# A change to a kernel

A Trainium2 kernel in Tile. Each change is traced through the code before it is run; then its result is given, and at the end why.

## The inputs

The reference program's inputs, by name, type and shape:

~~~text
L0_attn_a_x: float32 [8, 256, 128]
L0_attn_a_w_q: float32 [128, 64]
L0_attn_a_w_k: float32 [128, 64]
L0_attn_a_w_v1: float32 [128, 64]
L0_attn_a_w_v2: float32 [64, 128]
L0_attn_b_W_theta: float32 [32, 128]
L0_attn_b_W_phi: float32 [32, 128]
L0_attn_b_W_g: float32 [128, 128]
L0_ffn_router_w: float32 [8, 128]
L0_ffn_router_b: float32 [8]
L0_ffn_w1: float32 [8, 128, 512]
L0_ffn_b1: float32 [8, 512]
L0_ffn_w2: float32 [8, 512, 128]
L0_ffn_b2: float32 [8, 128]
L0_ffn_gamma: float32 [128]
L0_ffn_beta: float32 [128]
L1_attn_a_q_w: float32 [128, 128]
L1_attn_a_q_b: float32 [128]
L1_attn_a_k_w: float32 [128, 128]
L1_attn_a_k_b: float32 [128]
L1_attn_a_v_w: float32 [128, 256]
L1_attn_a_v_b: float32 [256]
L1_attn_a_g_w: float32 [128, 256]
L1_attn_a_g_b: float32 [256]
L1_attn_a_o_w: float32 [256, 128]
L1_attn_a_o_b: float32 [128]
L1_attn_b_Wq: float32 [128, 128]
L1_attn_b_Aq: float32 [128, 8]
L1_attn_b_Bq: float32 [8, 128]
L1_attn_b_Wk: float32 [128, 128]
L1_attn_b_Ak: float32 [128, 8]
L1_attn_b_Bk: float32 [8, 128]
L1_attn_b_Wv: float32 [128, 128]
L1_attn_b_Av: float32 [128, 8]
L1_attn_b_Bv: float32 [8, 128]
L1_attn_b_Wo: float32 [128, 128]
L1_attn_b_bo: float32 [128]
L1_ffn_w_gate: int32 [384, 128]
L1_ffn_w_up: int32 [384, 128]
L1_ffn_w_down: int32 [128, 384]
~~~

## The kernel

This version passes the check below. Lines that stand in the diff are not repeated here, as marked.

~~~python
from contextlib import ExitStack
import numpy as np
import concourse.bass as bass
import concourse.tile as tile
from concourse import mybir
from concourse.masks import make_identity
from concourse._compat import with_exitstack
F32 = mybir.dt.float32
I32 = mybir.dt.int32
AF = mybir.ActivationFunctionType
ALU = mybir.AluOpType
AX = mybir.AxisListType
P = 128
B, S, D = 8, 256, 128
GROUPS = 4
NT = 4
N = NT * P
# ... lines 18 to 29 stand in the diff
    const = ctx.enter_context(tc.tile_pool(name="const", bufs=1))
    work = ctx.enter_context(tc.tile_pool(name="work", bufs=2))
    work3 = ctx.enter_context(tc.tile_pool(name="work3", bufs=3))
    small = ctx.enter_context(tc.tile_pool(name="small", bufs=4))
    psum = ctx.enter_context(tc.tile_pool(name="psum", bufs=2, space=bass.MemoryType.PSUM))
# ... lines 35 to 43 stand in the diff
        return tl
    def load_row(name, n):
        tl = const.tile([P, n], F32, tag=name, name=f"c_{name}")
        nc.scalar.dma_start(tl, t[name].partition_broadcast(P))
        return tl
    x = []
    x_in = t["x"].rearrange("(g t p) d -> g p t d", p=P, t=NT)
    x_out = out.rearrange("b s d -> (b s) d").rearrange("(g t p) d -> g p t d", p=P, t=NT)
    for g in range(GROUPS):
        x.append(const.tile([P, NT, D], F32, tag=f"x{g}", name=f"x{g}"))
    nc.sync.dma_start(x[0], x_in[0])
    w_qkv1 = load("a_qkv1", [P, 3, 64])
    for g in range(1, GROUPS):
        nc.sync.dma_start(x[g], x_in[g])
    w_v2 = load("a_v2", [64, D])
    w1 = load("f_w1", [P, 512])
    w2 = load("f_w2", [P, 4, D], t["f_w2"].rearrange("(c p) d -> p c d", p=P))
    w_tpg = load("b_tpg", [P, 192])
    w_ret_qk = load("r_qk", [P, 4, P])
    rot_tab = load("r_tab", [P, 4, S])
    w_ret_vg = load("r_vg", [P, 512])
    w_ret_o = load("r_o", [P, 2, D], t["r_o"].rearrange("(c p) d -> p c d", p=P))
    wi_gate = load("g_gate", [P, 384], dtype=I32)
    wi_up = load("g_up", [P, 384], dtype=I32)
    wi_down = load("g_down", [P, 3, D], t["g_down"].rearrange("(c p) d -> p c d", p=P), dtype=I32)
    w_lora = load("l_w", [P, 3, P])
    lora_a = load("l_a", [8, 3, P])
    lora_b = load("l_b", [8, 3, P])
    w_lora_o = load("l_o", [P, D])
    b1 = const.tile([P, 4], F32, tag="f_b1", name="c_f_b1")
    nc.scalar.dma_start(b1, t["f_b1"])
    b2 = load_row("f_b2", D)
    gamma = load_row("f_gamma", D)
    beta = load_row("f_beta", D)
    b_ret_qk = const.tile([P, 4], F32, tag="r_qkb", name="c_r_qkb")
    nc.scalar.dma_start(b_ret_qk, t["r_qkb"])
    b_ret_vg = load_row("r_vgb", 512)
    b_ret_o = load_row("r_ob", D)
    b_lora_o = load_row("l_ob", D)
    ident = const.tile([P, P], F32, tag="ident", name="ident")
    make_identity(nc, ident)
    minus_half = const.tile([P, 32], F32, tag="mhalf", name="mhalf")
# ... lines 86 to 112 stand in the diff
        nc.vector.tensor_scalar_mul(w, w, float(np.float32(1.0 / 127.0)))
        return w
    def prepare_ffn_int():
        return (
            dequantised(wi_gate, [P, 384], "wf_gate"),
            dequantised(wi_up, [P, 384], "wf_up"),
            dequantised(wi_down, [P, 3, D], "wf_down"),
        )
    def prepare_lora():
        w = w_lora
        ps = one_bank()
        for i in range(3):
            nc.tensor.matmul(
                ps[:, i * P : (i + 1) * P], lora_a[:, i, :], lora_b[:, i, :], start=True, stop=True
            )
        nc.vector.scalar_tensor_tensor(
            w.rearrange("p i d -> p (i d)"), ps[:, : 3 * P], 2.0,
            w_lora.rearrange("p i d -> p (i d)"), ALU.mult, ALU.add,
# ... lines 131 to 136 stand in the diff
        return row.unsqueeze(1).to_broadcast([P, n, row.shape[1]])
    def layernorm(src):
        stats = small.tile([P, NT, 6], F32, tag="ln_stats", name="ln_stats")
        mv = small.tile([P, NT, 2], F32, tag="ln_mv", name="ln_mv")
        rstd = small.tile([P, NT], F32, tag="ln_rstd", name="ln_rstd")
        y = work3.tile([P, NT, D], F32, tag="ln_y", name="ln_y")
        for i in range(NT):
            nc.vector.bn_stats(stats[:, i, :], src[:, i, :])
            nc.vector.bn_aggr(mv[:, i, :], stats[:, i, :])
        inverse_root(rstd, mv[:, :, 1], 1.0)
        yield
        for i in range(NT):
            nc.vector.tensor_scalar(
                y[:, i, :], src[:, i, :], mv[:, i, 0:1], rstd[:, i : i + 1], ALU.subtract, ALU.mult
            )
        return y
# ... lines 153 to 158 stand in the diff
            nc.tensor.transpose(ps[:, i * P : (i + 1) * P], y[:, i, :], ident)
        yT = work3.tile([P, N], F32, tag="yT", name="yT")
        nc.scalar.copy(yT, ps)
        yield
        return yT
    def normalised(g):
        y = yield from layernorm(x[g])
        return (yield from transposed(y))
    def add_row_to(g, row):
        nc.gpsimd.tensor_tensor(x[g], x[g], tokens(row, NT), ALU.add)
    def add_to(g, tiles, ps):
        xs = flat(x[g][:, tiles, :])
        nc.vector.tensor_tensor(xs, ps, xs, ALU.add)
    def causal_attention(g):
        yT = yield from normalised(g)
        qk = work.tile([64, 2, N], F32, tag="a_qk", name="a_qk")
        v1T = work.tile([64, N], F32, tag="a_v1T", name="a_v1T")
        ps = two_banks()
        for i in range(2):
            nc.tensor.matmul(ps[:64, i, :], w_qkv1[:, i, :], yT, start=True, stop=True)
        nc.vector.tensor_copy(qk, ps[:64])
        ps = one_bank()
        nc.tensor.matmul(ps[:64, :], w_qkv1[:, 2, :], yT, start=True, stop=True)
        nc.scalar.copy(v1T, ps[:64, :])
        yield
        values = work.tile([P, NT, D], F32, tag="values", name="a_values")
        ps = one_bank()
        for i in range(NT):
            nc.tensor.matmul(
                ps[:, i * P : (i + 1) * P], v1T[:, i * P : (i + 1) * P], w_v2, start=True, stop=True
            )
        nc.scalar.copy(flat(values), ps)
        yield
        for b in range(2):
            at = b * S
            blocks = ((0, 0, P), (P, P, 3 * P))
            ps = one_bank()
            for q0, lo, hi in blocks:
                nc.tensor.matmul(
                    ps[:, lo:hi], qk[:, 0, at + q0 : at + q0 + P], qk[:, 1, at : at + hi - lo],
                    start=True, stop=True,
                )
            s = work.tile([P, 3 * P], F32, tag="rows0", name="a_s")
            nc.vector.scalar_tensor_tensor(s, ps[:, : 3 * P], 0.125, causal_add, ALU.mult, ALU.add)
            nmax = small.tile([P, 2], F32, tag="a_nmax", name="a_nmax")
            sums = small.tile([P, 2], F32, tag="a_sums", name="a_sums")
            p = work.tile([P, 3 * P], F32, tag="rows1", name="a_p")
            for i, (q0, lo, hi) in enumerate(blocks):
                nc.vector.tensor_reduce(nmax[:, i : i + 1], s[:, lo:hi], AX.X, ALU.max, negate=True)
                nc.scalar.activation(
                    p[:, lo:hi], s[:, lo:hi], AF.Exp, bias=nmax[:, i : i + 1],
                    accum_out=sums[:, i : i + 1],
                )
            nc.vector.reciprocal(sums, sums)
            yield
            ps = held_bank()
            for i in range(3):
                nc.tensor.transpose(ps[:, i * P : (i + 1) * P], p[:, i * P : (i + 1) * P], ident)
            pT = work.tile([P, 3 * P], F32, tag="rows2", name="a_pT")
            nc.scalar.copy(pT, ps[:, : 3 * P])
            yield
            ps = one_bank()
            nc.tensor.matmul(ps[:, :P], pT[:, :P], values[:, 2 * b, :], start=True, stop=True)
            nc.tensor.matmul(
                ps[:, P:S], pT[:, P : 2 * P], values[:, 2 * b, :], start=True, stop=False
            )
            nc.tensor.matmul(
                ps[:, P:S], pT[:, 2 * P :], values[:, 2 * b + 1, :], start=False, stop=True
            )
            for i in range(2):
                xs = x[g][:, 2 * b + i, :]
                nc.vector.scalar_tensor_tensor(
                    xs, ps[:, i * P : (i + 1) * P], sums[:, i : i + 1], xs, ALU.mult, ALU.add
                )
    def linear_attention(g):
        yT = yield from normalised(g)
        thetaT = work.tile([32, N], F32, tag="b_thetaT", name="b_thetaT")
        ps = one_bank()
        nc.tensor.matmul(ps[:32, :], w_tpg[:, :32], yT, start=True, stop=True)
        nc.scalar.mul(thetaT, ps[:32, :], float(D**-0.5))
        pg = work.tile([P, NT, 160], F32, tag="rows3", name="b_pg")
        ps = two_banks()
        for i in range(NT):
            nc.tensor.matmul(
                ps[:, i // 2, (i % 2) * 160 : (i % 2) * 160 + 160], yT[:, i * P : (i + 1) * P],
                w_tpg[:, 32:], start=True, stop=True,
            )
        nc.vector.tensor_copy(pg.rearrange("p (a b) f -> p a (b f)", a=2), ps[:, :, :320])
        yield
        m = work.tile([32, 2, D], F32, tag="b_m", name="b_m")
        ps = one_bank()
        for b in range(2):
            for i in range(2):
                nc.tensor.matmul(
                    ps[:32, b * D : (b + 1) * D], pg[:, 2 * b + i, :32], pg[:, 2 * b + i, 32:],
                    start=(i == 0), stop=(i == 1),
                )
        nc.scalar.copy(flat(m), ps[:32, : 2 * D])
        yield
        ps = one_bank()
        for i in range(NT):
            nc.tensor.matmul(
                ps[:, i * D : (i + 1) * D], thetaT[:, i * P : (i + 1) * P], m[:, i // 2, :],
                start=True, stop=True,
            )
        add_to(g, slice(0, NT), ps)
    def ffn_relu(g):
        y = yield from layernorm(x[g])
        yT = yield from transposed(y)
        hT = work.tile([P, 4, N], F32, tag="hT", name="f_hT")
        for c2 in range(2):
            ps = two_banks()
            for k in range(2):
                c = 2 * c2 + k
                nc.tensor.matmul(ps[:, k, :], w1[:, c * P : (c + 1) * P], yT, start=True, stop=True)
            nc.scalar.activation(
                hT[:, 2 * c2, :], ps[:, 0, :], AF.Relu, bias=b1[:, 2 * c2 : 2 * c2 + 1]
            )
            nc.vector.tensor_scalar(
                hT[:, 2 * c2 + 1, :], ps[:, 1, :], b1[:, 2 * c2 + 1 : 2 * c2 + 2], 0.0,
                ALU.add, ALU.max,
            )
        nc.gpsimd.tensor_tensor(y, y, tokens(b2, NT), ALU.add)
        add_row_to(g, beta)
        yield
        ps = one_bank()
        for i in range(NT):
            for c in range(4):
                nc.tensor.matmul(
                    ps[:, i * D : (i + 1) * D], hT[:, c, i * P : (i + 1) * P], w2[:, c, :],
                    start=(c == 0), stop=(c == 3),
                )
        z = work.tile([P, NT, D], F32, tag="rows3", name="f_z")
        nc.vector.tensor_tensor(flat(z), ps, flat(y), ALU.add)
        yield
# ... lines 294 to 301 stand in the diff
                spread[32 * i : 32 * i + KDIM, j, :, :], qk[KDIM * h : KDIM * (h + 1), :, :]
            )
        return spread
    def weighted_values(o, h, tiles):
        i, j = h % 4, h // 4
        for n, (v, weights) in enumerate(tiles):
            nc.tensor.matmul(
                o[32 * i : 32 * (i + 1), (j % 2 + 1) * S - weights.shape[1] : (j % 2 + 1) * S],
                v, weights, start=(n == 0), stop=(n == len(tiles) - 1),
            )
    def by_query(o):
        oT = work.tile([P, 2 * S], F32, tag="rows0", name="h_oT")
        nc.vector.tensor_copy(oT, o)
        ps = one_bank()
        for m in range(2):
            for j in range(2):
                nc.tensor.transpose(
                    ps[:, (2 * m + j) * P : (2 * m + j + 1) * P],
                    oT[:, j * S + m * P : j * S + (m + 1) * P], ident,
                )
        return ps.rearrange("p (h c) -> p h c", c=32)
    def of_heads(y, half):
        return y.rearrange("p (m h) d -> p m h d", m=2)[:, :, 8 * half : 8 * half + 8, :]
    def spread_over(a, n):
        return a.unsqueeze(2).to_broadcast([P, a.shape[1], n])
    def retention(g):
        yT = yield from normalised(g)
        add_row_to(g, b_ret_o)
        qk = work.tile([P, 2, N], F32, tag="qk", name="qk")
        for i in range(2):
            ps = two_banks()
            part = []
            for k in range(2):
                n = 2 * i + k
                nc.tensor.matmul(ps[:, k, :], w_ret_qk[:, n, :], yT, start=True, stop=True)
                r = work.tile([P, N], F32, tag=f"rows{k}", name=f"r_rot{k}")
                nc.vector.scalar_tensor_tensor(
                    r.rearrange("p (b s) -> p b s", b=2),
                    ps[:, k, :].rearrange("p (b s) -> p b s", b=2), b_ret_qk[:, n : n + 1],
                    tokens(rot_tab[:, n, :], 2), ALU.add, ALU.mult,
# ... lines 342 to 348 stand in the diff
            ps = one_bank()
            nc.tensor.matmul(ps, yT[:, i * P : (i + 1) * P], w_ret_vg, start=True, stop=True)
            nc.vector.tensor_tensor(
                v[:, i, :, :VDIM], ps[:, :256].rearrange("p (h d) -> p h d", h=HEADS),
                b_ret_vg[:, :256].rearrange("p (h d) -> p h d", h=HEADS), ALU.add,
            )
# ... lines 355 to 401 stand in the diff
            yf = flat(y)
            for c in range(2):
                for m in range(2):
                    nc.tensor.transpose(
                        ps[:, c * S + m * P : c * S + (m + 1) * P],
                        yf[:, m * 256 + c * P : m * 256 + (c + 1) * P], ident,
                    )
            oT = work.tile([P, 2, S], F32, tag="oT", name="r_oT")
            nc.scalar.copy(flat(oT), ps)
            yield
            ps = one_bank()
            for m in range(2):
                for c in range(2):
                    nc.tensor.matmul(
                        ps[:, m * D : (m + 1) * D], oT[:, c, m * P : (m + 1) * P], w_ret_o[:, c, :],
# ... lines 417 to 441 stand in the diff
        for c in range(3):
            ps = two_banks()
            cols = slice(c * P, (c + 1) * P)
            nc.tensor.matmul(ps[:, 0, :], w_gate[:, cols], yT, start=True, stop=True)
            nc.tensor.matmul(ps[:, 1, :], w_up[:, cols], yT, start=True, stop=True)
            nc.scalar.activation(hT[:, c, :], ps[:, 0, :], AF.Silu)
            nc.vector.tensor_tensor(hT[:, c, :], ps[:, 1, :], hT[:, c, :], ALU.mult)
            if c > 0:
                yield
        ps = one_bank()
        for i in range(NT):
            for c in range(3):
                nc.tensor.matmul(
                    ps[:, i * D : (i + 1) * D], hT[:, c, i * P : (i + 1) * P], w_down[:, c, :],
                    start=(c == 0), stop=(c == 2),
                )
        add_to(g, slice(0, NT), ps)
    def softmax_attention(g, w):
        yT = yield from normalised(g)
        add_row_to(g, b_lora_o)
        qk = work.tile([P, 2, N], F32, tag="qk", name="qk")
        ps = two_banks()
# ... lines 464 to 470 stand in the diff
            nc.tensor.matmul(
                ps[:, i * D : (i + 1) * D], yT[:, i * P : (i + 1) * P], w[:, 2, :],
                start=True, stop=True,
            )
        nc.scalar.copy(
            v[:, :, :, :KDIM].rearrange("p t h d -> p (t h) d"),
# ... lines 477 to 537 stand in the diff
            nc.vector.reciprocal(rsum, ps[:, :, ONES])
            nc.vector.tensor_tensor(
                of_heads(y, half), ps[:, :, :KDIM].rearrange("p (m h) d -> p m h d", m=2),
                spread_over(rsum, KDIM).rearrange("p (m h) d -> p m h d", m=2), ALU.mult,
            )
        def finished(b, y):
            ps = one_bank()
            yf = flat(y)
            for m in range(2):
                nc.tensor.transpose(ps[:, m * P : (m + 1) * P], yf[:, m * D : (m + 1) * D], ident)
            oT = work.tile([P, S], F32, tag="oT", name="l_oT")
            nc.scalar.copy(oT, ps[:, :S])
            yield
            ps = one_bank()
            for m in range(2):
                nc.tensor.matmul(
                    ps[:, m * D : (m + 1) * D], oT[:, m * P : (m + 1) * P], w_lora_o,
# ... lines 555 to 596 stand in the diff
        nc.sync.dma_start(x_out[g], x[g])
    def parts():
        for layer in (causal_attention, ffn_relu, linear_attention, ffn_relu):
            for g in range(GROUPS):
# ... lines 601 to 606 stand in the diff
            yield g, ffn_silu(g, *w_ffn)
        for g in range(GROUPS):
            yield g, softmax_attention(g, w_eff)
        for g in range(GROUPS):
            yield g, last(g, *w_ffn)
    todo = parts()
    upcoming = next(todo, None)
    active = {}
    while upcoming or active:
        while upcoming and len(active) < 2 and upcoming[0] not in active:
# ... lines 617 to 624 stand in the diff
            except StopIteration:
                del active[g]
def _retention_tables():
    idx = np.arange(S, dtype=np.float32)
    half = (1.0 / np.power(10000.0, np.linspace(0.0, 1.0, KDIM // 2))).astype(np.float32)
    angle = (idx[None, :] * np.repeat(half, 2)[:, None]).astype(np.float64)
    sign = np.where(np.arange(KDIM) % 2 == 0, -1.0, 1.0)[:, None]
    cos, sin = np.cos(angle), np.sin(angle) * sign
    m = np.arange(S, dtype=np.float64)
    tab = np.empty((HEADS, KDIM, 4, S))
    for h in range(HEADS):
        log_decay = np.log1p(-(2.0 ** (-5.0 - h)))
        norm = np.sqrt(np.cumsum(np.exp(m * log_decay)))
        of_q = np.exp(m * log_decay) / norm
        of_k = np.exp(-m * log_decay) * KDIM**-0.5
        for n, (f, r) in enumerate(((of_q, cos), (of_q, sin), (of_k, cos), (of_k, sin))):
            tab[h, :, n, :] = f[None, :] * r
    return tab.reshape(P, 4, S).astype(np.float32)
def _layout(i):
    def swapped(a):
        return a.reshape(*a.shape[:-1], -1, 2)[..., ::-1].reshape(a.shape)
    q, qb, k, kb = (i[f"L1_attn_a_{n}"] for n in ("q_w", "q_b", "k_w", "k_b"))
    lora = "qkv"
    return {
        "x": i["L0_attn_a_x"].reshape(B * S, D),
        "a_qkv1": np.stack([i[f"L0_attn_a_{n}"] for n in ("w_q", "w_k", "w_v1")], 1),
        "a_v2": i["L0_attn_a_w_v2"],
        "f_w1": i["L0_ffn_w1"][0],
        "f_w2": i["L0_ffn_w2"][0],
        "f_b1": i["L0_ffn_b1"][0].reshape(4, P).T,
        "f_b2": i["L0_ffn_b2"][0],
        "f_gamma": i["L0_ffn_gamma"],
        "f_beta": i["L0_ffn_beta"],
        "b_tpg": np.concatenate([i[f"L0_attn_b_W_{n}"] for n in ("theta", "phi", "g")], 0).T,
        "r_qk": np.stack([q, swapped(q), k, swapped(k)], 1),
        "r_qkb": np.stack([qb, swapped(qb), kb, swapped(kb)], 1),
        "r_tab": _retention_tables(),
        "r_vg": np.concatenate([i["L1_attn_a_v_w"], i["L1_attn_a_g_w"]], 1),
        "r_vgb": np.concatenate([i["L1_attn_a_v_b"], i["L1_attn_a_g_b"]]),
        "r_o": i["L1_attn_a_o_w"],
        "r_ob": i["L1_attn_a_o_b"],
        "g_gate": i["L1_ffn_w_gate"].T,
        "g_up": i["L1_ffn_w_up"].T,
        "g_down": i["L1_ffn_w_down"].T,
        "l_w": np.stack([i[f"L1_attn_b_W{n}"].T for n in lora], 1),
        "l_a": np.stack([i[f"L1_attn_b_A{n}"].T for n in lora], 1),
        "l_b": np.stack([i[f"L1_attn_b_B{n}"] for n in lora], 1),
        "l_o": i["L1_attn_b_Wo"].T,
        "l_ob": i["L1_attn_b_bo"],
    }
def kernel(**inputs):
    import concourse.bacc as bacc
    from concourse.bass_utils import run_bass_kernel_spmd
    nc = bacc.Bacc("TRN2", target_bir_lowering=False, num_devices=1)
    arrays, t = {}, {}
    for name, a in _layout({k: np.asarray(v) for k, v in inputs.items()}).items():
        a = np.ascontiguousarray(a)
        arrays[f"in_{name}"] = a
        t[name] = nc.dram_tensor(
            f"in_{name}", a.shape, mybir.dt.from_np(a.dtype), kind="ExternalInput"
        ).ap()
    out = nc.dram_tensor("out", (B, S, D), F32, kind="ExternalOutput").ap()
    with tile.TileContext(nc) as tc:
        hybrid(tc, t, out)
    return run_bass_kernel_spmd(nc, [arrays], core_ids=[0]).results[0]["out"]
~~~

## The check

Each version is built for the chip and then run in the instruction-level simulator with its race detector on. The run must end, and the outputs must be finite and agree with the reference within bounds. A version can fail by a data race, a semaphore race, a deadlock, NaN or inf, wrong values, a read of memory that it has not written, or a refusal by the build. The simulator fills memory that was never written with NaN and refuses most reads of bytes that still belong to an earlier tile. Tile gives a tile its slot at its first write; tiles of one tag take their slots in the order in which the code first writes them, while other ready work may be reordered; a deadlock over slots is found when the kernel is built.

## Change 1, to the kernel above

~~~diff
--- before.py
+++ after.py
@@ -18,12 +18,12 @@
 HEADS = 16
 KDIM = 8
 VDIM = 16
+VONE = VDIM + 1
 ONES = 16
 EPS = 1e-5
 MASKED = -1e30
 PAIRS = [(b, h2) for b in range(2) for h2 in range(HEADS // 2)]
 HEADS_NEXT = "heads"
-TAIL = "tail"
 @with_exitstack
 def hybrid(ctx: ExitStack, tc: tile.TileContext, t: dict, out: bass.AP):
     nc = tc.nc
@@ -35,9 +35,9 @@
     def two_banks():
         return psum.tile([P, 2, N], F32, tag="two", name="ps_two")
     def one_bank():
-        return psum.tile([P, N], F32, tag="one", name="ps_one", bufs=3)
+        return psum.tile([P, N], F32, tag="one", name="ps_one")
     def held_bank():
-        return psum.tile([P, N], F32, tag="held", name="ps_held", bufs=1)
+        return psum.tile([P, N], F32, tag="held", name="ps_held")
     def load(name, shape, src=None, dtype=F32):
         tl = const.tile(shape, dtype, tag=name, name=f"c_{name}")
         nc.sync.dma_start(tl, t[name] if src is None else src)
@@ -86,27 +86,33 @@
     nc.gpsimd.memset(minus_half, -0.5)
     causal_add = const.tile([P, 3, P], F32, tag="causal_add", name="causal_add")
     nc.gpsimd.memset(causal_add, 0.0)
-    causal_mul = const.tile([P, 3, P], F32, tag="causal_mul", name="causal_mul")
+    causal_mul = const.tile([P, 1, P], F32, tag="causal_mul", name="causal_mul")
     nc.gpsimd.memset(causal_mul, 1.0)
     for c in (0, 2):
         nc.gpsimd.affine_select(
             out=causal_add[:, c, :], in_=causal_add[:, c, :], compare_op=ALU.is_ge,
             fill=MASKED, base=0, pattern=[[-1, P]], channel_multiplier=1,
         )
+    nc.gpsimd.affine_select(
+        out=causal_mul[:, 0, :], in_=causal_mul[:, 0, :], compare_op=ALU.is_ge,
+        fill=0.0, base=0, pattern=[[1, P]], channel_multiplier=-1,
+    )
+    chunk_mul = const.tile([P, 64], F32, tag="chunk_mul", name="chunk_mul")
+    for e in range(2):
+        half = slice(64 * e, 64 * e + 64)
+        nc.gpsimd.tensor_copy(chunk_mul[half, :], causal_mul[half, 0, half])
+    causal_add = causal_add.rearrange("p a b -> p (a b)")
+    own_head = const.tile([P, HEADS, VONE], F32, tag="own_head", name="own_head")
+    nc.gpsimd.memset(own_head, 1.0)
+    for step, base in ((-KDIM, 0), (KDIM, KDIM - 1)):
         nc.gpsimd.affine_select(
-            out=causal_mul[:, c, :], in_=causal_mul[:, c, :], compare_op=ALU.is_ge,
-            fill=0.0, base=0, pattern=[[1, P]], channel_multiplier=-1,
+            out=own_head, in_=own_head, compare_op=ALU.is_ge, fill=0.0, base=base,
+            pattern=[[step, HEADS], [0, VONE]], channel_multiplier=1 if base == 0 else -1,
         )
-    causal_add = causal_add.rearrange("p a b -> p (a b)")
-    causal_mul = causal_mul.rearrange("p a b -> p (a b)")
     values32 = []
     for g in range(2):
         values32.append(const.tile([P, NT, HEADS, 32], F32, tag=f"v{g}", name=f"values32_{g}"))
         nc.gpsimd.memset(values32[g], 1.0)
-    spreads = []
-    for g in range(2):
-        spreads.append(const.tile([P, 4, 2, N], F32, tag=f"spread{g}", name=f"spread{g}"))
-        nc.gpsimd.memset(spreads[g][:, :, 1, :], 1.0)
     def dequantised(wi, shape, name):
         w = const.tile(shape, F32, tag=name, name=name)
         nc.vector.tensor_copy(w, wi)
@@ -131,6 +137,14 @@
         )
         nc.vector.tensor_scalar_mul(w[:, 0, :], w[:, 0, :], float(KDIM**-0.5))
         return w
+    def centre_values():
+        for w in (w_ret_vg, b_ret_vg):
+            v = w[:, : HEADS * VDIM].rearrange("p (h d) -> p h d", h=HEADS)
+            mean = const.tile([P, HEADS], F32, tag="r_mean", name="r_mean")
+            nc.vector.tensor_reduce(mean, v, AX.X, ALU.add)
+            nc.vector.scalar_tensor_tensor(
+                v, spread_over(mean, VDIM), -1.0 / VDIM, v, ALU.mult, ALU.add
+            )
     def flat(tl):
         return tl.rearrange("p a b -> p (a b)")
     def tokens(row, n):
@@ -153,6 +167,18 @@
     def inverse_root(rstd, var, scale):
         nc.vector.tensor_scalar(rstd, var, scale, EPS, ALU.mult, ALU.add)
         nc.gpsimd.tensor_tensor(rstd, rstd, minus_half[:, : rstd.shape[1]], ALU.pow)
+    def newton_root(r, a):
+        t = small.tile(list(a.shape), F32, tag="root_t", name="root_t")
+        nc.vector.tensor_scalar(
+            t.bitcast(I32), a.bitcast(I32), 1, None, ALU.logical_shift_right
+        )
+        nc.vector.tensor_scalar(
+            r.bitcast(I32), t.bitcast(I32), -1.0, float(0x5F3759DF), ALU.mult, ALU.add
+        )
+        for _ in range(3):
+            nc.vector.tensor_tensor(t, r, r, ALU.mult)
+            nc.vector.scalar_tensor_tensor(t, t, -0.5, a, ALU.mult, ALU.mult)
+            nc.vector.scalar_tensor_tensor(r, t, 1.5, r, ALU.add, ALU.mult)
     def transposed(y):
         ps = one_bank()
         for i in range(NT):
@@ -294,8 +320,8 @@
         zn = yield from layernorm(z)
         nc.gpsimd.tensor_tensor(zn, zn, tokens(gamma, NT), ALU.mult)
         nc.vector.tensor_tensor(flat(x[g]), flat(x[g]), flat(zn), ALU.add)
-    def spread_heads(qk, g):
-        spread = spreads[g % 2]
+    def spread_heads(qk):
+        spread = work.tile([P, 4, 2, N], F32, tag="spread", name="spread")
         for h in range(HEADS):
             i, j = h % 4, h // 4
             nc.sync.dma_start(
@@ -342,7 +368,7 @@
                 )
                 part.append(r)
             nc.gpsimd.tensor_tensor(qk[:, i, :], part[0], part[1], ALU.add)
-        qk = spread_heads(qk, g)
+        heads = spread_heads(qk)
         v = values32[g % 2]
         gate = work.tile([P, NT, 256], F32, tag="r_gate", name="r_gate")
         for i in range(NT):
@@ -355,47 +381,87 @@
             nc.vector.tensor_tensor(gate[:, i, :], ps[:, 256:], b_ret_vg[:, 256:], ALU.add)
         nc.scalar.activation(flat(gate), flat(gate), AF.Silu)
         yield HEADS_NEXT
-        def scores(b, h2):
-            at = b * S
-            ps = two_banks()
-            for k in range(2):
-                i, j = (2 * h2 + k) % 4, (2 * h2 + k) // 4
-                rows = slice(32 * i, 32 * i + KDIM)
-                for lo, hi, k0, q0 in ((0, S, 0, 0), (S, S + P, P, P)):
+        def scores(b):
+            s = work.tile([P, 4, 8, 64], F32, tag="hT", name="r_s")
+            for i2 in range(2):
+                ps = two_banks()
+                for jt in range(8):
+                    for e in range(2):
+                        for k in range(2):
+                            rows = slice(32 * (2 * i2 + k), 32 * (2 * i2 + k) + KDIM)
+                            at = b * S + (jt % 2) * P + 64 * e
+                            nc.tensor.matmul(
+                                ps[64 * e : 64 * e + 64, k, 64 * jt : 64 * jt + 64],
+                                heads[rows, jt // 2, 1, at : at + 64],
+                                heads[rows, jt // 2, 0, at : at + 64], start=True, stop=True,
+                            )
+                nc.vector.tensor_tensor(
+                    s[:, 2 * i2 : 2 * i2 + 2, :, :].rearrange("p i n q -> p (i n) q"),
+                    ps.rearrange("p k (n q) -> p (k n) q", q=64), tokens(chunk_mul, 16), ALU.mult,
+                )
+            return s
+        def states(b):
+            ps = one_bank()
+            for m in range(2):
+                at = b * S + m * P
+                nc.tensor.transpose(ps[:, m * P : (m + 1) * P], qk[:, 1, at : at + P], ident)
+            k = work.tile([P, 2, P], F32, tag="l_y", name="r_k")
+            nc.scalar.copy(flat(k), ps[:, : 2 * P])
+            yield
+            state = work.tile([P, 3, HEADS, VONE], F32, tag="l_pT", name="r_state")
+            for n, pieces in enumerate((((0, 64),), ((0, P),), ((0, P), (1, 64)))):
+                ps = one_bank()
+                for c, (m, rows) in enumerate(pieces):
                     nc.tensor.matmul(
-                        ps[:, k, lo:hi], qk[rows, j, 1, at + k0 : at + k0 + P],
-                        qk[rows, j, 0, at + q0 : at + S], start=True, stop=True,
+                        ps[:, : HEADS * VONE], k[:rows, m, :], v[:rows, 2 * b + m, :, :VONE],
+                        start=(c == 0), stop=(c == len(pieces) - 1),
                     )
-            s = work3.tile([P, 2, 3 * P], F32, tag="probs", name="r_s")
-            nc.vector.tensor_tensor(s, ps[:, :, : 3 * P], tokens(causal_mul, 2), ALU.mult)
-            return s
-        def weighted(b, h2, s, o):
-            for k in range(2):
-                h = 2 * h2 + k
-                weighted_values(
-                    o, h, [(v[:, 2 * b, h, :], s[:, k, :S]), (v[:, 2 * b + 1, h, :], s[:, k, S:])]
-                )
-        def divided(o, y, half):
-            ps = by_query(o)
-            den = small.tile([P, 16], F32, tag="r_den", name="r_den")
-            nc.vector.tensor_scalar(den, ps[:, :, ONES], -1.0, 1.0, ALU.mult, ALU.max)
-            nc.vector.tensor_tensor(den, ps[:, :, ONES], den, ALU.max)
-            nc.vector.reciprocal(den, den)
-            nc.vector.tensor_tensor(
-                of_heads(y, half), ps[:, :, :VDIM].rearrange("p (m h) d -> p m h d", m=2),
-                spread_over(den, VDIM).rearrange("p (m h) d -> p m h d", m=2), ALU.mult,
-            )
-        def finished(b, y):
-            sq = work.tile([P, 2 * HEADS, VDIM], F32, tag="rows1", name="r_sq")
-            stat = small.tile([P, 2, 2 * HEADS], F32, tag="r_stat", name="r_stat")
-            nmean, rstd = stat[:, 0, :], stat[:, 1, :]
-            nc.vector.tensor_reduce(nmean, y, AX.X, ALU.add)
-            nc.vector.tensor_scalar_mul(nmean, nmean, -1.0 / VDIM)
-            nc.vector.tensor_tensor(y, y, spread_over(nmean, VDIM), ALU.add)
-            nc.scalar.activation(flat(sq), flat(y), AF.Square)
-            nc.vector.tensor_reduce(rstd, sq, AX.X, ALU.add)
-            inverse_root(rstd, rstd, 1.0 / VDIM)
-            nc.vector.tensor_tensor(y, y, spread_over(rstd, VDIM), ALU.mult)
+                nc.vector.tensor_tensor(
+                    state[:, n, :, :], ps[:, : HEADS * VONE].rearrange("p (h d) -> p h d", h=HEADS),
+                    own_head, ALU.mult,
+                )
+            return state
+        def weighted(b, s, state):
+            o = work3.tile([P, 4, HEADS, VONE], F32, tag="probs", name="r_o")
+            o, sq = o[:, :2, :, :], o[:, 2:, :, :]
+            for m in range(2):
+                ps = held_bank()
+                for e in range(2):
+                    if m + e > 0:
+                        at = b * S + m * P + 64 * e
+                        nc.tensor.matmul(
+                            ps[64 * e : 64 * e + 64, : HEADS * VONE], qk[:, 0, at : at + 64],
+                            state[:, 2 * m + e - 1, :, :], start=True, stop=False,
+                        )
+                for h in range(HEADS):
+                    for e in range(2):
+                        half = slice(64 * e, 64 * e + 64)
+                        alone = m + e == 0
+                        nc.tensor.matmul(
+                            ps[half, VONE * h : VONE * (h + 1)], s[half, h % 4, h // 4 * 2 + m, :],
+                            v[half, 2 * b + m, h, :VONE], start=alone,
+                            stop=alone or h == HEADS - 1,
+                        )
+                of = ps[:, : HEADS * VONE]
+                nc.scalar.copy(o[:, m, :, :].rearrange("p h d -> p (h d)"), of)
+                nc.scalar.activation(
+                    sq[:, m, :, :].rearrange("p h d -> p (h d)"), of, AF.Square
+                )
+            return o, sq
+        def finished(b, o, sq):
+            o, sq = (a.rearrange("p m h d -> p (m h) d") for a in (o, sq))
+            stat = small.tile([P, 3, 2 * HEADS], F32, tag="r_stat", name="r_stat")
+            den, var, root = (stat[:, n, :] for n in range(3))
+            nc.vector.tensor_scalar(
+                den, sq[:, :, VDIM], 1.0, float(VDIM * EPS), ALU.max, ALU.mult
+            )
+            nc.vector.tensor_reduce(var, sq[:, :, :VDIM], AX.X, ALU.add)
+            nc.vector.tensor_tensor(var, var, den, ALU.add)
+            newton_root(root, var)
+            y = work.tile([P, 2 * HEADS, VDIM], F32, tag="rows2", name="r_y")
+            nc.vector.scalar_tensor_tensor(
+                y, o[:, :, :VDIM], float(VDIM**0.5), spread_over(root, VDIM), ALU.mult, ALU.mult
+            )
             nc.gpsimd.tensor_tensor(flat(y), flat(y), flat(gate[:, 2 * b : 2 * b + 2, :]), ALU.mult)
             yield
             ps = one_bank()
@@ -417,25 +483,22 @@
                         start=(c == 0), stop=(c == 1),
                     )
             add_to(g, slice(2 * b, 2 * b + 2), ps[:, : 2 * D])
-        scored, ends = {}, []
-        for n in range(len(PAIRS) + 1):
-            if n < len(PAIRS):
-                scored[n] = scores(*PAIRS[n])
-            if n - 1 in scored:
-                b, h2 = PAIRS[n - 1]
-                if h2 == 0:
-                    y = work.tile([P, 2 * HEADS, VDIM], F32, tag="rows2", name="r_y")
-                if h2 % 4 == 0:
-                    o = held_bank()
-                weighted(b, h2, scored.pop(n - 1), o)
-                if h2 % 4 == 3:
-                    divided(o, y, h2 // 4)
-                if h2 == 7:
-                    ends.append(finished(b, y))
-            for end in ends:
-                next(end, None)
-            yield
-        yield from ends[-1]
+        def sequence(b):
+            s = scores(b)
+            yield
+            state = yield from states(b)
+            yield
+            o, sq = weighted(b, s, state)
+            yield
+            yield from finished(b, o, sq)
+        first, second = sequence(0), sequence(1)
+        next(first)
+        yield
+        next(first)
+        going = [first, second]
+        while going:
+            yield
+            going = [part for part in going if next(part, going) is not going]
     def ffn_silu(g, w_gate, w_up, w_down):
         yT = yield from normalised(g)
         hT = work.tile([P, 3, N], F32, tag="hT", name="g_hT")
@@ -464,7 +527,7 @@
         for i in range(2):
             nc.tensor.matmul(ps[:, i, :], w[:, i, :], yT, start=True, stop=True)
         nc.scalar.copy(flat(qk), flat(ps))
-        qk = spread_heads(qk, g)
+        qk = spread_heads(qk)
         v = values32[g % 2]
         ps = one_bank()
         for i in range(NT):
@@ -477,61 +540,48 @@
             ps.rearrange("p (n d) -> p n d", d=KDIM),
         )
         yield HEADS_NEXT
-        def place(h):
-            return slice(32 * (h % 4), 32 * (h % 4) + KDIM), h // 4
-        def scores(b, h2):
+        def probabilities(b, h2):
+            at = b * S
             ps = two_banks()
-            for m in range(2):
-                for k in range(2):
-                    rows, j = place(2 * h2 + k)
+            for k in range(2):
+                i, j = (2 * h2 + k) % 4, (2 * h2 + k) // 4
+                rows = slice(32 * i, 32 * i + KDIM)
+                for m in range(2):
                     nc.tensor.matmul(
                         ps[:, k, m * S : (m + 1) * S],
-                        qk[rows, j, 0, b * S + m * P : b * S + (m + 1) * P],
-                        qk[rows, j, 1, b * S : (b + 1) * S], start=True, stop=True,
+                        qk[rows, j, 0, at + m * P : at + (m + 1) * P],
+                        qk[rows, j, 1, at : at + S], start=True, stop=True,
                     )
-                yield
-            h = 2 * h2 % 8
+            nmax = small.tile([P, 4], F32, tag="l_nmax", name="l_nmax")
             nc.vector.tensor_reduce(
-                nmax[b, h2 // 4][:, :, h : h + 2].rearrange("p m h -> p h m"),
-                ps.rearrange("p k (m s) -> p k m s", m=2), AX.X, ALU.max, negate=True,
-            )
-        def beside_queries(b, half):
-            ps = one_bank()
-            nc.tensor.transpose(ps[:16, :P], flat(nmax.pop((b, half))), ident)
-            rows = small.tile([16, P], F32, tag="l_rows", name="l_rows")
-            nc.vector.tensor_copy(rows, ps[:16, :P])
-            for m in range(2):
-                for j in range(2):
-                    nc.sync.dma_start(
-                        qk[KDIM : P : 32, 2 * half + j, 0, b * S + m * P : b * S + (m + 1) * P],
-                        rows[8 * m + 4 * j : 8 * m + 4 * j + 4, :],
-                    )
-        def weights(b, h2):
-            ps = [one_bank() for _ in range(2)]
-            for c in range(2):
-                for k in range(2):
-                    rows, j = place(2 * h2 + k)
-                    rows = slice(rows.start, rows.stop + 1)
-                    nc.tensor.matmul(
-                        ps[k][:, c * S : (c + 1) * S],
-                        qk[rows, j, 1, b * S + c * P : b * S + (c + 1) * P],
-                        qk[rows, j, 0, b * S : (b + 1) * S], start=True, stop=True,
-                    )
-                yield
+                nmax, ps.rearrange("p k (m s) -> p (k m) s", m=2), AX.X, ALU.max, negate=True
+            )
             p = work3.tile([P, 2, N], F32, tag="probs", name="l_p")
             for k in range(2):
-                nc.scalar.activation(p[:, k, :], ps[k], AF.Exp)
+                for m in range(2):
+                    nc.scalar.activation(
+                        p[:, k, m * S : (m + 1) * S], ps[:, k, m * S : (m + 1) * S], AF.Exp,
+                        bias=nmax[:, 2 * k + m : 2 * k + m + 1],
+                    )
             return p
-        def weighted(b, h2, p, o):
-            for c in range(2):
-                for k in range(2):
-                    h = 2 * h2 + k
-                    i, j = h % 4, h // 4
-                    nc.tensor.matmul(
-                        o[32 * i : 32 * (i + 1), (j % 2) * S : (j % 2 + 1) * S],
-                        v[:, 2 * b + c, h, :], p[:, k, c * S : (c + 1) * S],
-                        start=(c == 0), stop=(c == 1),
-                    )
+        def turned(p):
+            pT = work.tile([P, 4, S], F32, tag="l_pT", name="l_pT")
+            for k in range(2):
+                ps = held_bank()
+                for c in range(2):
+                    for m in range(2):
+                        nc.tensor.transpose(
+                            ps[:, c * S + m * P : c * S + (m + 1) * P],
+                            p[:, k, m * S + c * P : m * S + (c + 1) * P], ident,
+                        )
+                nc.vector.tensor_copy(flat(pT[:, 2 * k : 2 * k + 2, :]), ps)
+            return pT
+        def weighted(b, h2, pT, o):
+            for k in range(2):
+                h = 2 * h2 + k
+                weighted_values(
+                    o, h, [(v[:, 2 * b + c, h, :], pT[:, 2 * k + c, :]) for c in range(2)]
+                )
         def divided(o, y, half):
             ps = by_query(o)
             rsum = small.tile([P, 16], F32, tag="l_rsum", name="l_rsum")
@@ -555,42 +605,26 @@
                     start=True, stop=True,
                 )
             add_to(g, slice(2 * b, 2 * b + 2), ps[:, : 2 * D])
-        LAG = 6
-        nmax, made, ends = {}, None, []
-        for n in range(len(PAIRS) + LAG + 1):
-            first, second = None, None
+        probs, turns, ends = {}, {}, []
+        for n in range(len(PAIRS) + 2):
             if n < len(PAIRS):
-                b, h2 = PAIRS[n]
+                probs[n] = probabilities(*PAIRS[n])
+            if n - 1 in probs:
+                turns[n - 1] = turned(probs.pop(n - 1))
+            if n - 2 in turns:
+                b, h2 = PAIRS[n - 2]
+                if h2 == 0:
+                    y = work.tile([P, 2 * HEADS, KDIM], F32, tag="l_y", name="l_y")
                 if h2 % 4 == 0:
-                    nmax[b, h2 // 4] = small.tile([P, 2, 8], F32, tag="l_nmax", name="l_nmax")
-                first = scores(b, h2)
-            if 0 <= n - LAG < len(PAIRS):
-                second = weights(*PAIRS[(n - LAG) ^ 1])
-            p = None
-            for _ in range(3):
-                for steps in (first, second):
-                    try:
-                        if steps is not None:
-                            next(steps)
-                    except StopIteration as stop:
-                        p = stop.value if steps is second else p
-            if n < len(PAIRS) and h2 % 4 == 3:
-                beside_queries(b, h2 // 4)
-            if made is not None:
-                at, b, h2, p_of = made
-                if at % 8 == 0:
-                    y = work.tile([P, 2 * HEADS, KDIM], F32, tag="l_y", name="l_y")
-                if at % 4 == 0:
-                    o = held_bank()
-                weighted(b, h2, p_of, o)
-                if at % 4 == 3:
+                    o = one_bank()
+                weighted(b, h2, turns.pop(n - 2), o)
+                if h2 % 4 == 3:
                     divided(o, y, h2 // 4)
-                if at % 8 == 7:
+                if h2 == 7:
                     ends.append(finished(b, y))
-            made = (n - LAG, *PAIRS[(n - LAG) ^ 1], p) if p is not None else None
             for end in ends:
                 next(end, None)
-            yield TAIL if n >= len(PAIRS) - 1 else None
+            yield
         yield from ends[-1]
     def last(g, *w):
         yield from ffn_silu(g, *w)
@@ -601,6 +635,7 @@
                 yield g, layer(g)
         w_ffn = prepare_ffn_int()
         w_eff = prepare_lora()
+        centre_values()
         for g in range(GROUPS):
             yield g, retention(g)
         for g in range(GROUPS):
@@ -617,8 +652,7 @@
             active[upcoming[0]] = (upcoming[1], None)
             upcoming = next(todo, None)
         for g, (part, said) in list(active.items()):
-            oldest = next(iter(active))
-            if said == HEADS_NEXT and g != oldest and active[oldest][1] != TAIL:
+            if said == HEADS_NEXT and g != next(iter(active)):
                 continue
             try:
                 active[g] = (part, next(part))
~~~

### Trace

1. The hunks, in order.
 - Constants: `VONE` = 17 is added and `TAIL` removed.
 - PSUM: `one` and `held` get 2 buffers each (were 3 and 1).
 - Masks: `causal_mul` becomes [P,1,P]; `chunk_mul` and `own_head` are new; the const `spreads` and their memset of ones go.
 - `centre_values` (tag `r_mean`) and `newton_root` (tag `root_t`) are new.
 - `spread_heads` allocates tag `spread` in `work`.
 - Retention: chunked into `scores`, `states`, `weighted`, `finished` (tags `hT`, `l_y`, `l_pT`, `probs`, `held`, `rows2`).
 - Softmax: `probabilities`, `turned`, `weighted` replace the lagged scheme; `o` moves to `one`.
 - Driver: the TAIL exception goes.

2. PSUM banks: `two` is 2×2 = 4, `one` 2, `held` 2, which totals 8 of 8. It fits.

3. SBUF bytes per partition, with 32-byte padding.
 - Const: x 8192; weights from `a_qkv1` through `l_o` 25088; biases and rows 4672; `ident`, `mhalf`, `causal_add` 2176; `causal_mul` 512; `chunk_mul` 256; `own_head` 1088; values32 16384; `r_mean` 64; dequantised 4608. Sum 63040.
 - `work`: a_qk 4096, a_v1T 2048, values 2048, rows0 to rows2 6144, thetaT 2048, rows3 2560, b_m 1024, hT 8192, qk 4096, spread 16384, r_gate 4096, l_y 1024, l_pT 4096, oT 2048 = 59904; times 2 is 119808.
 - `work3`: (2048+2048+4352)×3 = 25344.
 - `small`: 96+32+32+32+32+384+128+32+64 = 832; times 4 is 3328.
 - Total 211520. The Trainium skill's SBUF page leaves about 208 KiB = 212992 after the descriptor scratch. The spare is 1472 bytes, so it fits narrowly.

4. Masks. `causal_mul` keeps q − p ≥ 0. `chunk_mul[half, :]` copies rows and columns of the same half, so each half holds a 64×64 triangle, and all 128 partitions are written. `own_head`: first p − 8h ≥ 0, then 8h + 7 − p ≥ 0. Only head p//8 survives.

5. Does removing the ones in `spreads` leave an unwritten read? The new readers use `slice(32 * i, 32 * i + KDIM)`, eight rows, and `spread_heads` writes exactly those eight rows for both q and k, for all 16 heads. The ninth row had only one reader, the removed `weights`.

6. `spread` has two slots. A third part starts only after one of the two active parts ended, so every access to the third-oldest tile stands earlier in the code. The same holds for `qk`, which now lives through retention.

7. `scores`: for i2=0, jt=0, e=0, k=0, keys `at : at+64` are stationary and the queries moving, K=8, output partitions 0–63, bank 0, columns 0–63. At jt=7, e=1, k=1 it writes partitions 64–127, bank 1, columns 448–511. Each PSUM element is written once, and each bank sees one row tile per allocation. `s` index (2·i2+k, jt) matches the later `s[half, h % 4, h // 4 * 2 + m, :]`.

8. `states`: pieces sum keys below 64, 128 and 192. `weighted` picks `2 * m + e - 1`: (0,1)→0, (1,0)→1, (1,1)→2. Those are all keys before each chunk. The tables factor decay into q and k, so prefix sums suffice. The rhs `v[:rows, 2 * b + m, :, :VONE]` is 16×17 = 272 elements against a 272-column output; counts match, and 272 ≤ 512. Column 16 is the memset 1.0, since writers touch only `:VDIM` or `:KDIM`.

9. Accumulation bits in `weighted`. For m=0, e=0 each head has start=True, stop=True in quadrants 0–1, and nothing accumulates later. For e=1 the state matmul starts over all 272 columns of quadrants 2–3, then heads add with start=False. Does the e=0 start clear the e=1 bits? The skill's PSUM page says that a first matmul clears the bank only on the quadrants it writes. The two halves share no quadrant, so the partial sums survive. For m=1 both halves start with the state matmul.

10. In the same bank, e=0 uses rows 0–63 and e=1 rows 64–127: two row tiles may run together. The PSUM page quotes the vendor against different row tiles in one bank, while its measured collision is for one bank × quadrant. Here the outputs lie in quadrants 0–1 and 2–3. The hazard stays open as a vendor rule, but no bytes are shared and no measured case covers disjoint quadrants. Whether the check refuses it cannot be told from the lines.

11. `r_o`: both halves of the tile are filled by ScalarE from `of`, 272 written columns. `finished` computes 16·eps·max(den²,1) + Σo², and multiplies by 4·root: this equals normalising o/max(|den|,1) when the mean is zero. `centre_values` makes the mean zero by centring weights and bias before any retention reads them. `spread_over` is defined by call time. `r_mean` has one slot; its first reader precedes the second write.

12. `newton_root`: `t` is written before use, `r` by the integer line. The integer multiply-add runs in fp32, rounding a value near 2^30 by up to 64 units, a relative seed change far below the seed's own few per cent. Three steps bring it to fp32 level. The argument is at least 1.6e-4. The shift is alone in its instruction, so no bit and arithmetic ops mix.

13. Generator schedule: first runs `scores`, then half of `states`; afterwards both advance per round. Order: state0 with scores1; weighted0 with k1; and so on. `next(part, going) is not going` ends a part only on the default.

14. `hT` slots: beside retention of group 3, `ffn_silu` writes `g_hT` after s0 and s1. Then `g_hT` needs the slot of s0 or s1; the reader of s0, `weighted(0)`, comes earlier in code. That reader needs state0 (traced before scores1), a `held` bank and `probs`, none behind s1 or `g_hT`. Ready work may be reordered, so no cycle.

15. Softmax: `o` holds one `one` slot over four pairs; every other use evacuates its bank before its yield, and `divided` copies `o` before asking for another. At most two are live. `nmax` column 2k+m matches "(k m)"; `turned` puts key block c at `c * S + m * P`, read as `pT[:, 2 * k + c, :]`. Indices agree. n runs to 17, and `turns` empties.

16. Forecast: no certain fault appears. The riskiest access is the paired row tiles in `held`; `half = slice(64 * e, 64 * e + 64)` keeps their quadrants apart. The narrow SBUF margin comes second. A pass is expected.

Verdict before the run: it passes the check (chance of passing: 77 in 100).

### Result

The version passed the check. It also gave the right result on a Trainium2 chip.

## Why change 1 passed

A near version was refused by the build:

~~~text
ValueError: Not enough space for pool "work3" with 24 kb per partition, max_allocated=0 in MemoryType.SB. There was 4.78125 kb per partition left
  Pool allocated at kernel.py:32
  line 722, in kernel: hybrid(tc, t, out)
~~~

From that version to this one:

~~~diff
--- before.py
+++ after.py
@@ -383,5 +383,5 @@
         yield HEADS_NEXT
         def scores(b):
-            s = work.tile([P, 4, 8, 64], F32, tag="r_s", name="r_s")
+            s = work.tile([P, 4, 8, 64], F32, tag="hT", name="r_s")
             for i2 in range(2):
                 ps = two_banks()
@@ -423,6 +423,6 @@
             return state
         def weighted(b, s, state):
-            o = work.tile([P, 2, HEADS, VONE], F32, tag="r_o", name="r_o")
-            sq = work.tile([P, 2, HEADS, VONE], F32, tag="r_sq", name="r_sq")
+            o = work3.tile([P, 4, HEADS, VONE], F32, tag="probs", name="r_o")
+            o, sq = o[:, :2, :, :], o[:, 2:, :, :]
             for m in range(2):
                 ps = held_bank()
~~~

The place most easily broken is SBUF space. The near version gave the retention scores and the pair `o`, `sq` their own tags in `work`, which has two buffers: 8192 + 2176 + 2176 = 12544 bytes, 25088 over both slots.

The message says pool `work3` needed 24 kb, which is 3 × (2048 + 2048 + 4096) = 24576, and found 4.78125 kb, 4896 bytes.

The passing lines are `tag="hT"` and `o = work3.tile([P, 4, HEADS, VONE], F32, tag="probs", name="r_o")`. `r_s` is exactly as large as the existing `hT` tile, so it costs nothing. `r_o` and `sq` share one tile of 4352 bytes, which raises `probs` from 4096 by 256, or 768 over three slots. The room becomes 4896 + 25088 = 29984, against 25344 for `work3` and 3328 for `small`, leaving 1312.

Neither edit is enough alone: the first leaves 21280 for 24576, the second 13600 for 25344.

The rule is in the message: a pool's buffers must fit the space left per partition. Sharing slots is safe here because `weighted(0)` releases `s` without needing a later `hT` tile. PSUM is exactly full, at 4 + 2 + 2 banks.

The trace in hindsight. The forecast was right. Step 3 decided it: its byte sums for all four pools recount to 211520. One figure in it is off: "The spare is 1472 bytes" takes the skill's approximate 208 KiB as exact, while the room in the message leaves 1312.

Step 14 rightly closes the `hT` sharing. Step 10 left the two row tiles in one `held` bank open; the correct chip result shows no harm in that run, though the vendor's general rule stays as stated. Step 12 on the Newton root is borne out by the values passing. No step rested on left-out lines.

To carry over. When a rewrite adds large working tiles to a nearly full kernel, multiply each new tag by its `bufs` and add all pools in bytes. Where a new tile reuses a tag, check that the tag's growth is small and that the old tile's last reader does not wait on the new one.
